# Macaron block: convolutional attention, gated expert feed-forward, dilated middle attention

A Trainium2 kernel in raw Bass, and a series of changes to it. Each change is traced through the code, then its result is given.

The kernel runs sixteen units, two passes over eight batch rows, and `walk` gives every engine the same 64 ticks per iteration with up to four units in flight at offsets `back` of 2, 1, 0 and -1. For each unit the engines normalise `f_xn`, form projections, pack split queries and keys into `Qp` and `Kp` through DRAM, run softmax attention, and then run eight experts whose gated outputs Pool adds into `yacc`. A middle attention step runs in iterations 6 to 13 and stores its result in `stream`, which the second pass reads. Engines are ordered by semaphores, most of whose waits are counted per unit through `u.count`, and a `wait` for a Python `int` of 0 or less emits nothing. Sync issues the tick-ordered loads and stores, Pool loads the expert weights and computes low parts and sums, and the vector engine gates and normalises.

## The inputs

The reference program's inputs, by name, type and shape:

~~~text
L0_attn_x: float32 [8, 512, 128]
L0_attn_Wq: float32 [128, 128]
L0_attn_bq: float32 [128]
L0_attn_Wk: float32 [128, 128]
L0_attn_bk: float32 [128]
L0_attn_Wv: float32 [128, 128]
L0_attn_bv: float32 [128]
L0_attn_Wo: float32 [128, 128]
L0_attn_bo: float32 [128]
L0_ffn_conv_w: float32 [128, 128, 3]
L0_ffn_conv_b: float32 [128]
L0_ffn_wqkv: float32 [384, 128]
L0_ffn_bqkv: float32 [384]
L0_ffn_wo: float32 [128, 128]
L0_ffn_bo: float32 [128]
L0_ffn_ln1_g: float32 [128]
L0_ffn_ln1_b: float32 [128]
L0_ffn_gate_w: float32 [128, 8]
L0_ffn_gate_b: float32 [8]
L0_ffn_w1: float32 [8, 128, 512]
L0_ffn_b1: float32 [8, 512]
L0_ffn_w2: float32 [8, 512, 128]
L0_ffn_b2: float32 [8, 128]
L0_ffn_ln2_g: float32 [128]
L0_ffn_ln2_b: float32 [128]
~~~

## The kernel

This version passes the check below. Parts that the changes do not touch are left out, as marked.

~~~python
from contextlib import ExitStack
import numpy as np
import concourse.bass as bass
from concourse import mybir
ALU = mybir.AluOpType
ACT = mybir.ActivationFunctionType
AX = mybir.AxisListType
F32 = mybir.dt.float32
F32R = mybir.dt.float32r
BF16 = mybir.dt.bfloat16
B, S, D = 8, 512, 128
H, DH = 16, 8
E, FF = 8, 512
TC = S // 128
FC = FF // 128
G, HG = 4, 4
SEG, DIL = 64, 4
EPS = 1e-5
SCALE = float(DH) ** -0.5
UNITS = 2 * B
PART_OF_ROW = ((0, 0, 0, 1, 1, 2), (0, 1, 2, 0, 1, 0))
PAIRS = len(PART_OF_ROW[0])
SCORE_ROWS = 96
MAX_ROW = 96
TWO_ONES = float(np.array([0x3F803F80], np.uint32).view(np.float32)[0])
TICKS = 64
P2_AT = 24
PV_LAG = 5
EXPERTS_AT = 112
DOWN_LAG = 7
RING = 4
GATE_RING = 4
MID_FIRST = 6
class Unit:
    def __init__(self, number, parity):
        self.n, self.parity = number, parity
    def count(self, per_unit, k):
        return per_unit * self.n + k
def wait(eng, sem, value):
    if isinstance(value, int) and value <= 0:
        return
    eng.wait_ge(sem, value)
def macaron(nc, x, Wq, bq, Wk, bk, Wv, bv, Wo, bo, conv_w, conv_b, wqkv, bqkv, wo, bo2, ln1_g, ln1_b,
            gate_w, gate_b, w1, b1, w2, b2, ln2_g, ln2_b, out):
    with ExitStack() as ctx:
        def sb(name, shape, dt=F32):
            return ctx.enter_context(nc.sbuf_tensor(name, shape, dt))
        def psum(name):
            return ctx.enter_context(nc.psum_tensor(name, [128, 512], F32))
        def sem(name):
            return ctx.enter_context(nc.semaphore(name))
# ... lines 52 to 65 left out
        NV = E * FC + 8 + E
        cols = sb("cols", [128, NV])
        (V_CONV, V_BQ, V_BK, V_G1, V_B1, V_MBQ, V_MBK, V_MBV) = range(E * FC, E * FC + 8)
        V_B2 = E * FC + 8
        names = ["bv_b", "bo_b", "g2_b", "b2_b", "mbo_b"]
        bv_b, bo_b, g2_b, b2_b, mbo_b = (sb(n, [128, D]) for n in names)
        gb_b = sb("gb_b", [128, E])
        ident, heads8 = sb("ident", [128, 128]), sb("heads8", [128, 128])
# ... lines 74 to 81 left out
        rest = sb("rest", [128, S])
        Qp, Kp = sb("Qp", [128, H, S], BF16), sb("Kp", [128, H, S], BF16)
        V = [sb(f"V{p}", [128, TC, H, DH + 1]) for p in range(2)]
        negmax = sb("negmax", [128, 2, HG * TC])
# ... lines 86 to 105 left out
        NSG = S // SEG
# ... lines 107 to 116 left out
        dram = [nc.dram_tensor(f"{n}_dram", [3, H, DH, S], BF16).ap() for n in ("q_parts", "k_parts")]
        stream = nc.dram_tensor("stream_dram", [B, S, D], F32).ap()
        gate_dram = nc.dram_tensor("gate_dram", [E, S], F32).ap()
        s = {}
        for n in """
            ld_x ld_vec ld_small ld_conv ld_qkv ld_wo ld_mid ld_bc
            zero_v k_zero pack_zero ident0 ident_ready held_dve held_sp heads0 heads1 heads_ready mask_ready g2_half
            set_vT set_cols set_cT set_ch set_cl set_qT set_qh set_ql set_oT set_mh set_ml
            set_wh set_wl
# ... lines 126 to 129 left out
            c_gate f_in e_in e_stored m_in m_in2 m_stored c_lg c_gmax c_lg2 c_eg c_gsum c_ginv c_pr c_prT c_prTs
            h_mm h_hi h_full h_lo h_lo_last y_mm y_gated y_acc
            e_T e_t e_zn e_zg e_zb e_x
            m_xn m_xT m_xh m_xl m_q m_mq m_k m_qk m_s m_max m_sc m_ex m_sum m_inv m_wt m_w m_v m_o m_out m_t
            m_x
        """.split():
            assert n not in s, n
            s[n] = sem(n)
        def col(k):
            return cols[:, k:k + 1]
        def chunk(ap, c):
            return ap[:, c * 128:(c + 1) * 128]
        def rows_of(dram, b):
            at = dram[b:b + 1] if isinstance(b, int) else dram[bass.ds(b, 1)]
            return at.rearrange("a (c p) d -> p (a c) d", p=128)
        def chunks(tile):
            return tile[:].rearrange("p (c d) -> p c d", c=TC)
        s["ld_w"] = [sem(f"ld_w{k}") for k in range(GATE_RING)]
        LAST_UNIT = UNITS - 1
        misc_uses = sorted(
            [(17 + 16 * g - TICKS * b, b, "a_m3r", 4, g + 1) for g, b in ((0, 0), (1, 0), (2, 0), (3, 1))]
            + [(44 + 16 * g - TICKS * b, b, "a_norm", 4, g + 1) for g, b in ((0, 0), (1, 0), (2, 1), (3, 1))]
            + [(31, 1, "c_cTs", 1, 1), (34, 1, "c_x1p", 1, 1), (46, 1, "c_x1f", 1, 1), (50, 1, "c_lg", 1, 1),
               (54, 1, "c_prTs", 1, 1), (55, 2, "e_t", 1, 1)]
# ... lines 154 to 159 left out
        def in_iteration(i0, back):
            if back == "mid":
                return MID_FIRST <= i0 < MID_FIRST + B
            return 0 <= i0 - back <= LAST_UNIT
        def wait_misc(pe, tick, i, i0):
            before = [(t, b, n, per, k, 0) for t, b, n, per, k in misc_uses if t < tick]
            earlier = [(t, b, n, per, k, 1) for t, b, n, per, k in misc_uses]
            for t, b, n, per, k, ago in reversed(earlier + before):
                if in_iteration(i0 - ago, b):
                    u = i - ago - (MID_FIRST if b == "mid" else b)
                    name = "a_r1" if n == "a_m3r" else n
                    wait(pe, s[name], per * u + k)
                    return
        def run(eng, iteration):
            for i in (-1, 0, 1):
                iteration(i, i % 2, i)
            for a, b in ((2, MID_FIRST), (MID_FIRST, MID_FIRST + B)):
                with eng.Fori(a, b, 2) as r:
                    iteration(r, 0, a + 2)
                    iteration(r + 1, 1, a + 3)
            for i in (14, 15, 16, 17):
                iteration(i, i % 2, i)
        def walk(i, parity, i0, unit_tick, mid_tick=None):
            for t in range(TICKS):
                if mid_tick and in_iteration(i0, "mid"):
                    mid_tick(t, Unit(i - MID_FIRST, parity), i, i0)
                for back in (2, 1, 0, -1):
                    if in_iteration(i0, back):
                        unit_tick(t + TICKS * back, Unit(i - back, (parity - back) % 2), t, i, i0)
        def staged(k):
            return gate_b128[:, k % GATE_RING, :], s["ld_w"][k % GATE_RING], 16 * (k // GATE_RING + 1)
        def split_of(k):
            if k < E:
                return [w[:, k * FF:(k + 1) * FF] for w in (w1h, w1l)]
            return [w[:, (k - E) * FC:(k - E + 1) * FC, :].rearrange("p f d -> p (f d)") for w in (w2h, w2l)]
        def is_last(T, t, i0):
            return i0 - (T - t) // TICKS == LAST_UNIT
        def wait_lo(eng, u, k, last):
            if last and k > 0:
                wait(eng, s["h_lo_last"], k)
            else:
                wait(eng, s["h_lo"], u.count(32, k))
        SPLIT_EVERY = TICKS // (2 * E)
        NM_AT = {17 + 16 * g: g for g in range(G)}
        CTX_AT = {44 + 16 * g: g for g in range(G)}
        LOADS_AT = {-16: 0, -6: 1, 9: 2, 25: 3}
        block = ctx.enter_context(nc.Block())
        @block.sync
        def _(sp):
            def load(dst, src, name):
                sp.dma_start(dst, src).then_inc(s[name], 16)
            def row(v):
                return v.rearrange("(a n) -> a n", a=1)
# ... lines 213 to 223 left out
            for k, v in enumerate((Wq, Wk, Wv)):
                load(mws[:, k, :], v, "ld_mid")
            for dst, v in ((bv_b, bqkv[2 * D:3 * D]), (bo_b, bo2), (g2_b, ln2_g),
                           (b2_b, ln2_b), (mbo_b, bo)):
                load(dst[:], v.partition_broadcast(128), "ld_bc")
            load(gb_b[:], gate_b.partition_broadcast(128), "ld_bc")
            load(mwo[:], Wo, "ld_small")
            load(gws[:], gate_w, "ld_small")
            load(stream[B // 2:], x[B // 2:], "ld_x")
            def wait_sp(sem, value):
                wait(sp, sem, value)
                sp.sem_inc(s["held_sp"], 1)
            def tick(T, u, t, i, i0):
                for k, at in ((0, 40 - TICKS), (1, 43 - TICKS)):
                    if T == at:
                        wait_sp(s["f_p3"], u.count(2, k + 1))
                        wait_sp(s["pack_in"], u.count(192 * G, 0))
                        sp.dma_start(dram[k].rearrange("a h d q -> (h d) a q"), parts[k][:]).then_inc(s["parts_out"], 16)
                if T in LOADS_AT:
                    g = LOADS_AT[T]
                    wait_sp(s["parts_out"], u.count(32, 32))
                    wait_sp(s["a_s2"], (u.n - 1) * 64 + 16 * g + 16)
                    wait_sp(s["pack_zero"], 2)
                    wait_sp(s["pack_in"], u.count(192 * G, 192 * g))
                    hs = slice(g * HG, (g + 1) * HG)
                    for k, packed in ((0, Qp), (1, Kp)):
                        for row, part in enumerate(PART_OF_ROW[k]):
                            sp.dma_start(packed[row * DH:(row + 1) * DH, hs, :],
                                         dram[k][part, hs, :, :].rearrange("h d q -> d h q"))\
                                .then_inc(s["pack_in"], 16)
                if T - 2 in NM_AT:
                    g = NM_AT[T - 2]
                    wait_sp(s["a_m3"], u.count(4, g + 1))
                    wait_sp(s["pack_zero"], 2)
                    for part in range(3):
                        sp.dma_start(Qp[MAX_ROW + part:MAX_ROW + part + 1, g * HG:(g + 1) * HG, :],
                                     m_parts[:, part, :]).then_inc(s["a_m_in"], 16)
                if T == 119:
                    wait_sp(s["c_prTs"], u.count(1, 1))
                    wait_sp(s["gate_in"], u.count(32, 0))
                    sp.dma_start(gate_dram, gateT[:]).then_inc(s["gate_out"], 16)
                for half, at in ((0, 120), (1, 151)):
                    if T == at:
                        es = slice(half * GATE_RING, (half + 1) * GATE_RING)
                        wait_sp(s["gate_out"], u.count(16, 16))
                        wait_sp(s["y_gated"], u.count(8, half * GATE_RING))
                        if i0 < 2:
                            sp.wait_ge(s["set_wl"], 2 * E)
                        wait_sp(s["gate_in"], u.count(32, 16 * half))
                        sp.dma_start(gate_b128[:], gate_dram[es].partition_broadcast(128))\
                            .then_inc(s["gate_in"], 16)
                if T == 18 - TICKS and i0 >= 0:
                    wait_sp(s["f_xT"], u.count(1, 0))
                    if i0 < MID_FIRST:
                        sp.dma_start(chunks(f_xn), rows_of(x, u.n % B)).then_inc(s["f_in"], 16)
                    else:
                        sp.wait_ge(s["ld_x"], 16)
                        wait_sp(s["m_stored"], (u.n - (B - 2)) * 16)
                        sp.dma_start(chunks(f_xn), rows_of(stream, u.n % B)).then_inc(s["f_in"], 16)
                if T == 180:
                    wait_sp(s["e_stored"], u.count(16, 0))
                    if i0 > MID_FIRST:
                        wait_sp(s["m_stored"], ended_mids(i, i0) * 16 + 16)
                    src = rows_of(x, u.n % B) if i0 < MID_FIRST else rows_of(stream, u.n % B)
                    sp.dma_start(chunks(resid), src).then_inc(s["e_in"], 16)
                if T == 191:
                    wait_sp(s["e_x"], u.count(1, 1))
                    sp.dma_start(rows_of(out, u.n % B), chunks(resid)).then_inc(s["e_stored"], 16)
            def ended_mids(i, i0):
                return i - MID_FIRST + 1 if i0 < MID_FIRST + B else B
            def mid(t, b, i, i0):
                if t == 0:
                    wait_sp(s["e_stored"], (b.n + 1) * 16)
                    wait_sp(s["m_out"], b.count(1, 0))
                    sp.dma_start(chunks(m_xn), rows_of(out, b.n % B)).then_inc(s["m_in"], 16)
                if t == 20:
                    wait_sp(s["e_stored"], (i - 2) * 16)
                    sp.dma_start(chunks(resid), rows_of(out, b.n % B)).then_inc(s["m_in2"], 16)
                if t == 30:
                    wait_sp(s["m_x"], b.count(1, 1))
                    sp.dma_start(rows_of(stream, b.n % B), chunks(resid)).then_inc(s["m_stored"], 16)
# ... lines 305 to 308 left out
        def _(pool):
            pool.memset(ident[:], 0.0).then_inc(s["ident0"], 1)
            pool.wait_ge(s["ident0"], 1)
            pool.affine_select(out=ident[:], in_=ident[:], compare_op=ALU.not_equal, fill=1.0, base=0,
                               pattern=[[-1, 128]], channel_multiplier=1).then_inc(s["ident_ready"], 1)
            pool.memset(Qp[:].bitcast(F32), 0.0).then_inc(s["pack_zero"], 1)
            pool.memset(minus_half[:], -0.5).then_inc(s["heads0"], 1)
            pool.memset(eps_t[:], EPS).then_inc(s["heads0"], 1)
            pool.memset(heads8[:], 1.0).then_inc(s["heads0"], 1)
            pool.wait_ge(s["heads0"], 3)
            blocks = heads8[:].rearrange("p (h d) -> p h d", d=DH)
            pool.affine_select(out=blocks, in_=blocks, compare_op=ALU.is_ge, fill=0.0, base=0,
                               pattern=[[-DH, H], [0, DH]], channel_multiplier=1).then_inc(s["heads1"], 1)
            pool.wait_ge(s["heads1"], 1)
            pool.affine_select(out=blocks, in_=blocks, compare_op=ALU.is_ge, fill=0.0, base=DH - 1,
                               pattern=[[DH, H], [0, DH]], channel_multiplier=-1).then_inc(s["heads_ready"], 1)
            pool.wait_ge(s["ld_bc"], 16 * 6)
            pool.tensor_scalar(g2_b[:], g2_b[:], 0.5, None, ALU.mult).then_inc(s["g2_half"], 1)
            pool.tensor_scalar(b2_b[:], b2_b[:], 0.5, None, ALU.mult).then_inc(s["g2_half"], 1)
            def load_expert(k):
                src = w1[k] if k < E else w2[k - E].rearrange("(f p) d -> p f d", p=128)
                dst, loaded, _ = staged(k)
                if k >= E:
                    dst = dst.rearrange("p (f d) -> p f d", f=FC)
                if k >= GATE_RING:
                    pool.wait_ge(s["set_wl"], k + 1 - GATE_RING)
                pool.dma_start(dst, src).then_inc(loaded, 16)
            for k in range(GATE_RING):
                load_expert(k)
            def inv_std(key, n):
                _, mv, ve, rs = ln[key]
                wait(pool, s[f"{key}_mv"], n + 1)
                pool.tensor_tensor(ve[:], mv[:, :, 1], eps_t[:], ALU.add).then_inc(s[f"{key}_ve"], 1)
                wait(pool, s[f"{key}_ve"], n + 1)
                pool.tensor_tensor(ve[:], ve[:], minus_half[:], ALU.pow).then_inc(s[f"{key}_rs"], 1)
            def per_chunk(v):
                return v[:].unsqueeze(1).to_broadcast([128, TC, D])
            def tick(T, u, t, i, i0):
                if i0 == 0 and T == t and t % SPLIT_EVERY == 0:
                    k = t // SPLIT_EVERY
                    high, low = split_of(k)
                    pool.wait_ge(s["set_wh"], k + 1)
                    pool.tensor_tensor(low, staged(k)[0], high.bitcast(F32), ALU.subtract).then_inc(s["set_wl"], 1)
                if i0 == 0 and T == t and t % SPLIT_EVERY == 1 and t // SPLIT_EVERY + GATE_RING < 2 * E:
                    load_expert(t // SPLIT_EVERY + GATE_RING)
                if T == 22 - TICKS:
                    inv_std("f", u.n)
                if T == 100:
                    inv_std("c", u.n)
                m = T - EXPERTS_AT - 1
                if 0 <= m < 64 and m % 2 == 0 and not is_last(T, t, i0):
                    n = m // 2
                    wait(pool, s["h_hi"], u.count(32, n + 1))
                    wait(pool, s["y_mm"], u.count(32, n + 1 - RING))
                    pool.tensor_tensor(hidl[:, n % RING, :], hid[:, n % 2, :], hidh[:, n % RING, :].bitcast(F32),
                                       ALU.subtract).then_inc(s["h_lo"], 1)
                m = T - EXPERTS_AT - DOWN_LAG - 7
                if 0 <= m < 64 and m % 8 == 0:
                    e = m // 8
                    wait(pool, s["y_gated"], u.count(8, e + 1))
                    wait(pool, s["y_acc"], u.count(8, e))
                    ya = yacc[u.parity]
                    pool.tensor_tensor(ya[:], ya[:], gated[:], ALU.add).then_inc(s["y_acc"], 1)
                if T == 185:
                    inv_std("e", u.n)
                if T == 187:
                    wait(pool, s["e_zn"], u.count(1, 1))
                    wait(pool, s["g2_half"], 2)
                    pool.tensor_tensor(zn[:].rearrange("p (c d) -> p c d", c=TC),
                                       zn[:].rearrange("p (c d) -> p c d", c=TC), per_chunk(g2_b), ALU.mult)\
                        .then_inc(s["e_zg"], 1)
                    wait(pool, s["e_zg"], u.count(1, 1))
                    pool.tensor_tensor(zn[:].rearrange("p (c d) -> p c d", c=TC),
                                       zn[:].rearrange("p (c d) -> p c d", c=TC), per_chunk(b2_b), ALU.add)\
                        .then_inc(s["e_zb"], 1)
            def mid(t, b, i, i0):
                if t == 4:
                    inv_std("m", b.n)
            run(pool, lambda i, p, i0: walk(i, p, i0, tick, mid))
        @block.scalar
        def _(act):
            def set_up():
                act.wait_ge(s["set_cT"], 1)
                act.activation(cwh[:].rearrange("p j o -> p (j o)"), turned_conv[:, 0:3 * D], ACT.Copy)\
                    .then_inc(s["set_ch"], 1)
                act.wait_ge(s["set_qT"], 1)
                act.activation(qkh[:].rearrange("p j o -> p (j o)"), turned_qkv[:, 0:2 * D], ACT.Copy)\
                    .then_inc(s["set_qh"], 1)
                act.wait_ge(s["set_cols"], 1)
            def tick(T, u, t, i, i0):
                if i0 == 0 and T == t and t % SPLIT_EVERY == 0:
                    k = t // SPLIT_EVERY
                    src, loaded, value = staged(k)
                    act.wait_ge(loaded, value)
                    act.activation(split_of(k)[0], src, ACT.Copy).then_inc(s["set_wh"], 1)
                if T == 26 - TICKS:
                    wait(act, s["f_xT"], u.count(1, 1))
                    wait(act, s["f_conv"], u.count(1, 0))
# ... lines 407 to 410 left out
                    if i0 < 0:
                        set_up()
                if T == 36 - TICKS:
                    wait(act, s["f_conv"], u.count(1, 1))
                    wait(act, s["f_qk"], u.count(2, 0))
                    act.activation(ch[:], misc[:], ACT.Identity, bias=col(V_CONV)).then_inc(s["f_ch"], 1)
                    wait(act, s["c_x1"], u.n - 1)
                    act.activation(conv[u.parity][:], misc[:], ACT.Identity, bias=col(V_CONV))\
                        .then_inc(s["f_c"], 1)
                for k, at, bias in ((0, 38 - TICKS, V_BQ), (1, 41 - TICKS, V_BK)):
                    if T == at:
                        wait(act, s["f_qk"], u.count(2, k + 1))
                        wait(act, s["parts_out"], u.count(32, 0))
                        act.activation(parts[k][:, 0, :], misc[:], ACT.Identity, bias=col(bias))\
                            .then_inc(s["f_p1"], 1)
                    if T == at + 1:
                        wait(act, s["f_r1"], u.count(2, k + 1))
                        act.activation(parts[k][:, 1, :], rest[:], ACT.Copy).then_inc(s["f_p2"], 1)
                        if i0 < 0 and k == 1:
                            act.wait_ge(s["ld_mid"], 48)
                            act.activation(mwh[:], mws, ACT.Copy).then_inc(s["set_mh"], 1)
# ... lines 432 to 467 left out
                m = T - EXPERTS_AT
                if 0 <= m < 64 and m % 2 == 0:
                    n = m // 2
                    wait(act, s["h_mm"], u.count(32, n + 1))
                    wait_lo(act, u, n - 1, is_last(T, t, i0))
                    act.activation(hid[:, n % 2, :], hid_ps[:], ACT.Relu, bias=col(n)).then_inc(s["h_full"], 1)
                if T == 183:
# ... lines 475 to 478 left out
            def mid(t, b, i, i0):
                if t == 8:
                    wait(act, s["m_xT"], b.count(1, 1))
                    wait(act, s["f_conv"], i + 1)
                    act.activation(mxh, misc[:], ACT.Copy).then_inc(s["m_xh"], 1)
                if t == 10:
                    wait(act, s["m_q"], b.count(1, 1))
                    act.activation(mq[:], misc[:], ACT.Identity, bias=col(V_MBQ)).then_inc(s["m_mq"], 1)
                if t == 21:
                    wait(act, s["m_sc"], b.count(1, 1))
                    act.activation(m_xn[:], m_xn[:], ACT.Exp, scale=SCALE).then_inc(s["m_ex"], 1)
            def iteration(i, p, i0):
                if i0 == 0:
                    act.wait_ge(s["set_oT"], 1)
                    act.wait_ge(s["set_ml"], 1)
                walk(i, p, i0, tick, mid)
            run(act, iteration)
        @block.vector
        def _(dve):
            for p in range(2):
                dve.memset(V[p][:], 1.0)
            for z in (xh, xl):
                dve.memset(z[:].bitcast(F32), 0.0)
            dve.memset(ctx_ps[:], 0.0).then_inc(s["zero_v"], 1)
            def set_up():
                dve.wait_ge(s["set_vT"], 1)
                dve.tensor_copy(cols[:], turned_vec[:, 0:NV]).then_inc(s["set_cols"], 1)
                dve.wait_ge(s["set_ch"], 1)
                dve.tensor_tensor(cwl[:].rearrange("p j o -> p (j o)"), turned_conv[:, 0:3 * D],
                                  cwh[:].bitcast(F32).rearrange("p j o -> p (j o)"), ALU.subtract)\
                    .then_inc(s["set_cl"], 1)
                dve.wait_ge(s["set_qh"], 1)
                dve.tensor_tensor(qkl[:].rearrange("p j o -> p (j o)"), turned_qkv[:, 0:2 * D],
                                  qkh[:].bitcast(F32).rearrange("p j o -> p (j o)"), ALU.subtract)
                dve.tensor_copy(wvT[:], turned_qkv[:, 2 * D:3 * D]).then_inc(s["set_ql"], 1)
            def set_up_rest():
                dve.wait_ge(s["set_oT"], 1)
                dve.tensor_copy(woT[:], turned_wo[:, 0:D])
                dve.wait_ge(s["set_mh"], 1)
                dve.tensor_tensor(mwl[:], mws, mwh[:].bitcast(F32), ALU.subtract).then_inc(s["set_ml"], 1)
                dve.wait_ge(s["heads_ready"], 1)
                dve.tensor_reduce(dil_mask[:], heads8[:].rearrange("p (a r d) -> p r a d", r=DIL, d=DH), AX.XY,
                                  ALU.max).then_inc(s["mask_ready"], 1)
                dve.memset(Kp[:].bitcast(F32), 0.0).then_inc(s["k_zero"], 1)
                dve.wait_ge(s["k_zero"], 1)
                dve.memset(Kp[MAX_ROW:MAX_ROW + 3].bitcast(F32), TWO_ONES).then_inc(s["pack_zero"], 1)
                dve.wait_ge(s["ld_bc"], 16 * 6)
            def moments(key, n, src):
                st, mv, _, _ = ln[key]
                for c in range(TC):
                    last = dve.bn_stats(st[:, c, :], src(c))
                last.then_inc(s[f"{key}_bn"], 1)
                wait(dve, s[f"{key}_bn"], n + 1)
                dve.sem_inc(s["held_dve"], 1)
                for c in range(TC):
                    last = dve.bn_aggr(mv[:, c, :], st[:, c, :])
                last.then_inc(s[f"{key}_mv"], 1)
            def normalise(key, n, dst, src, done):
                _, mv, rs, _ = ln[key]
                wait(dve, s[f"{key}_rs"], n + 1)
                for c in range(TC):
                    last = dve.tensor_scalar(chunk(dst, c), src(c), mv[:, c, 0:1], rs[:, c:c + 1],
                                             ALU.subtract, ALU.mult)
                last.then_inc(s[done], 1)
            def tick(T, u, t, i, i0):
                m = T - EXPERTS_AT - 1
                if 0 <= m < 64 and m % 2 == 0:
                    n = m // 2
                    wait(dve, s["h_full"], u.count(32, n + 1))
                    wait(dve, s["y_mm"], u.count(32, n + 1 - RING))
                    dve.tensor_copy(hidh[:, n % RING, :], hid[:, n % 2, :]).then_inc(s["h_hi"], 1)
                    if is_last(T, t, i0):
                        wait(dve, s["h_hi"], u.count(32, n + 1))
                        dve.tensor_tensor(hidl[:, n % RING, :], hid[:, n % 2, :],
                                          hidh[:, n % RING, :].bitcast(F32), ALU.subtract).then_inc(s["h_lo_last"], 1)
                m = T - EXPERTS_AT - DOWN_LAG - 6
                if 0 <= m < 64 and m % 8 == 0:
                    e = m // 8
                    wait(dve, s["y_mm"], u.count(32, 4 * e + 4))
                    wait(dve, s["gate_in"], u.count(32, 16 * (e // GATE_RING + 1)))
                    wait(dve, s["y_acc"], u.count(8, e))
                    dve.scalar_tensor_tensor(out=gated[:], in0=y_ps[:], scalar=col(V_B2 + e),
                                             in1=gate_b128[:, e % GATE_RING, :], op0=ALU.add, op1=ALU.mult)\
                        .then_inc(s["y_gated"], 1)
                if T == 184:
                    wait(dve, s["e_t"], u.count(1, 1))
                    moments("e", u.n, lambda c: chunk(zn, c))
                if T == 186:
                    normalise("e", u.n, zn, lambda c: chunk(zn, c), "e_zn")
                if T == 190:
                    wait(dve, s["e_zb"], u.count(1, 1))
                    wait(dve, s["e_in"], u.count(16, 16))
                    dve.tensor_tensor(resid[:], resid[:], zn[:], ALU.add).then_inc(s["e_x"], 1)
                if 0 <= T < 64:
                    h, qc = divmod(T, TC)
                    g = h // HG
# ... lines 575 to 589 left out
                if T in CTX_AT:
# ... lines 591 to 596 left out
                    dve.tensor_tensor(ctxs[:, :, g * HG:(g + 1) * HG, :], turned[:, :, :, 0:DH],
                                      rden[:].unsqueeze(3).to_broadcast([128, TC, HG, DH]), ALU.mult)\
                        .then_inc(s["a_norm"], 1)
                if T == 98:
# ... lines 601 to 611 left out
                if T == 110:
                    wait(dve, s["c_x1h"], u.count(1, 1))
                    wait(dve, s["e_T"], u.n - 1)
                    dve.tensor_scalar(yacc[u.parity][:], misc[:], col(V_G1), col(V_B1), ALU.mult, ALU.add)\
                        .then_inc(s["c_x1f"], 1)
                if T == 111:
# ... lines 618 to 630 left out
                if T == 116:
# ... lines 632 to 636 left out
                    dve.tensor_tensor(gate[u.parity][:], eg[:], ginv[:].unsqueeze(2).to_broadcast([128, TC, E]),
                                      ALU.mult).then_inc(s["c_pr"], 1)
                if T == 21 - TICKS:
                    wait(dve, s["f_in"], u.count(16, 16))
                    moments("f", u.n, lambda c: chunk(f_xn, c))
                if T == 23 - TICKS:
                    normalise("f", u.n, f_xn, lambda c: chunk(f_xn, c), "f_xn")
                if T == 26 - TICKS:
                    wait(dve, s["f_xh"], u.count(1, 1))
                    dve.tensor_tensor(xl[:, 1:S + 1], misc[:], xh[:, 1:S + 1].bitcast(F32), ALU.subtract)\
                        .then_inc(s["f_xl"], 1)
                    if i0 < 0:
                        set_up()
                if T == 36 - TICKS:
                    wait(dve, s["f_c"], u.count(1, 1))
                    dve.scalar_tensor_tensor(out=cl[:], in0=misc[:], scalar=col(V_CONV),
                                             in1=ch[:].bitcast(F32), op0=ALU.add, op1=ALU.subtract)\
                        .then_inc(s["f_cl"], 1)
                for k, at, bias in ((0, 38 - TICKS, V_BQ), (1, 41 - TICKS, V_BK)):
                    if T == at:
                        wait(dve, s["f_p1"], u.count(2, k + 1))
                        wait(dve, s["f_p3"], u.count(2, k))
                        dve.scalar_tensor_tensor(out=rest[:], in0=misc[:], scalar=col(bias),
                                                 in1=parts[k][:, 0, :], op0=ALU.add, op1=ALU.subtract)\
                            .then_inc(s["f_r1"], 1)
                    if T == at + 1:
                        wait(dve, s["f_p2"], u.count(2, k + 1))
                        dve.tensor_tensor(parts[k][:, 2, :], rest[:], parts[k][:, 1, :], ALU.subtract)\
                            .then_inc(s["f_p3"], 1)
                        if i0 < 0 and k == 1:
                            set_up_rest()
                if T == 58 - TICKS:
                    wait(dve, s["f_v"], u.count(1, 1))
                    wait(dve, s["a_pv"], (u.n - 1) * 16)
# ... lines 671 to 674 left out
            def by_offset(ap):
                return ap.rearrange("p (n s r) -> p n r s", n=NSG, r=DIL)
            def over_steps(v):
                return v[:].unsqueeze(3).to_broadcast([128, NSG, DIL, SEG // DIL])
            def mid(t, b, i, i0):
# ... lines 680 to 687 left out
                if t == 14:
                    wait(dve, s["m_k"], b.count(1, 1))
                    wait(dve, s["m_mq"], b.count(1, 1))
                    dve.scalar_tensor_tensor(out=mq[:], in0=misc[:], scalar=col(V_MBK), in1=mq[:],
                                             op0=ALU.add, op1=ALU.mult).then_inc(s["m_qk"], 1)
                if t == 20:
                    wait(dve, s["m_s"], b.count(1, 1))
# ... lines 695 to 698 left out
                if t == 22:
# ... lines 700 to 705 left out
                    dve.tensor_tensor(mwt[:], minv[:], dil_mask[:].unsqueeze(1).to_broadcast([128, NSG, DIL]),
                                      ALU.mult).then_inc(s["m_wt"], 1)
                if t == 22:
                    wait(dve, s["m_wt"], b.count(1, 1))
                    dve.tensor_tensor(by_offset(m_xn[:]), by_offset(m_xn[:]), over_steps(mwt), ALU.mult)\
                        .then_inc(s["m_w"], 1)
                if t == 23:
                    wait(dve, s["m_v"], b.count(1, 1))
                    wait(dve, s["m_w"], b.count(1, 1))
                    dve.scalar_tensor_tensor(out=m_xn[:], in0=misc[:], scalar=col(V_MBV), in1=m_xn[:],
                                             op0=ALU.add, op1=ALU.mult).then_inc(s["m_o"], 1)
                if t == 27:
                    wait(dve, s["m_out"], b.count(1, 1))
# ... lines 719 to 728 left out
        def _(pe):
            def three(dst, hi, lo, rhi, rlo, start=True, stop=True):
                pe.matmul(dst, hi, rhi, start=start, stop=False)
                pe.matmul(dst, hi, rlo, start=False, stop=False)
                return pe.matmul(dst, lo, rhi, start=False, stop=stop)
            def set_up():
                pe.wait_ge(s["ld_vec"], 16 * (E + 8))
                pe.transpose(turned_vec[:, 0:NV], vec_rows, ident[0:NV, 0:NV]).then_inc(s["set_vT"], 1)
                pe.wait_ge(s["ld_conv"], 16)
                for j in range(3):
                    last = pe.transpose(turned_conv[:, j * D:(j + 1) * D], conv_raw[:, :, j], ident[:])
                last.then_inc(s["set_cT"], 1)
                pe.wait_ge(s["ld_qkv"], 16)
                for j in range(3):
                    last = pe.transpose(turned_qkv[:, j * D:(j + 1) * D], wqkv_raw[:, j, :], ident[:])
                last.then_inc(s["set_qT"], 1)
                pe.wait_ge(s["ld_wo"], 16)
                pe.transpose(turned_wo[:, 0:D], wo_raw, ident[:]).then_inc(s["set_oT"], 1)
                pe.wait_ge(s["ld_small"], 32)
                pe.wait_ge(s["set_ql"], 1)
            pe.wait_ge(s["ident_ready"], 1)
            def tick(T, u, t, i, i0):
                p = u.parity
                if T == 26 - TICKS:
                    wait_misc(pe, t, i, i0)
                    wait(pe, s["f_xn"], u.count(1, 1))
# ... lines 755 to 757 left out
                    if i0 < 0:
                        set_up()
                if T == 36 - TICKS:
                    wait_misc(pe, t, i, i0)
                    wait(pe, s["f_xl"], u.count(1, 1))
# ... lines 763 to 765 left out
                    last.then_inc(s["f_conv"], 1)
                for k, at in ((0, 38 - TICKS), (1, 41 - TICKS)):
                    if T == at:
                        wait_misc(pe, t, i, i0)
                        wait(pe, s["f_cl"], u.count(1, 1))
                        three(misc[:], qkh[:, k, :], qkl[:, k, :], ch[:], cl[:]).then_inc(s["f_qk"], 1)
                if T == 58 - TICKS:
                    wait_misc(pe, t, i, i0)
                    wait(pe, s["f_c"], u.count(1, 1))
# ... lines 775 to 819 left out
                if T == 183:
                    wait_misc(pe, t, i, i0)
                    wait(pe, s["y_acc"], u.count(8, 8))
                    for c in range(TC):
                        last = pe.transpose(chunk(misc, c), chunk(yacc[p], c), ident[:])
                    last.then_inc(s["e_T"], 1)
                if P2_AT <= T < P2_AT + 64:
# ... lines 827 to 831 left out
                    wait(pe, s["a_exp"], u.count(64, k - 1))
                    pe.matmul(score2[k % 2][:], Kp[:, g * HG + j, kc * 128:(kc + 1) * 128],
                              Qp[:, g * HG + j, :], start=True, stop=True).then_inc(s["a_s2"], 1)
                if 0 <= T < 64:
# ... lines 836 to 839 left out
                    pe.matmul(score1[T % 2][:], Qp[0:SCORE_ROWS, h, qc * 128:(qc + 1) * 128],
                              Kp[0:SCORE_ROWS, h, :], start=True, stop=True).then_inc(s["a_s1"], 1)
                k = T - P2_AT - PV_LAG
                if 0 <= k < 64 and k % HG == 0:
# ... lines 844 to 866 left out
                if 0 <= m < 64 and m % 2 == 0:
                    n = m // 2
                    e, f = divmod(n, FC)
                    wait_lo(pe, u, n + 1, is_last(T, t, i0))
                    if f == 0:
                        wait(pe, s["y_gated"], u.count(8, e))
# ... lines 873 to 899 left out
_INS = ["L0_attn_x", "L0_attn_Wq", "L0_attn_bq", "L0_attn_Wk", "L0_attn_bk", "L0_attn_Wv", "L0_attn_bv",
# ... lines 901 to 903 left out
def kernel(**inputs):
    import concourse.bacc as bacc
    from concourse.bass_utils import run_bass_kernel_spmd
    nc = bacc.Bacc("TRN2", target_bir_lowering=False, num_devices=1)
    arrays, args = {}, []
    for name in _INS:
        a = np.ascontiguousarray(inputs[name])
        arrays[f"in_{name}"] = a
        args.append(nc.dram_tensor(f"in_{name}", a.shape, mybir.dt.from_np(a.dtype), kind="ExternalInput").ap())
    args.append(nc.dram_tensor("out", (B, S, D), F32, kind="ExternalOutput").ap())
    macaron(nc, *args)
    return run_bass_kernel_spmd(nc, [arrays], core_ids=[0]).results[0]["out"]
~~~

## The check

Each version is built for the chip and then run in the instruction-level simulator with its race detector on. The run must end, and the outputs must be finite and agree with the reference within bounds. A version can fail by a data race (a PSUM bank conflict among them), a semaphore race, a deadlock, NaN or inf, wrong values, a read of memory that it has not written, or a refusal by the build. The simulator fills memory that was never written with NaN and refuses most reads of bytes that still belong to an earlier tile.

## Change 1, to the kernel above

~~~diff
--- before.py
+++ after.py
@@ -243,7 +243,7 @@
                     g = LOADS_AT[T]
                     wait_sp(s["parts_out"], u.count(32, 32))
                     wait_sp(s["a_s2"], (u.n - 1) * 64 + 16 * g + 16)
-                    wait_sp(s["pack_zero"], 2)
+                    wait_sp(s["pack_zero"], 1)
                     wait_sp(s["pack_in"], u.count(192 * G, 192 * g))
                     hs = slice(g * HG, (g + 1) * HG)
                     for k, packed in ((0, Qp), (1, Kp)):
@@ -254,15 +254,15 @@
                 if T - 2 in NM_AT:
                     g = NM_AT[T - 2]
                     wait_sp(s["a_m3"], u.count(4, g + 1))
-                    wait_sp(s["pack_zero"], 2)
+                    wait_sp(s["pack_zero"], 1)
                     for part in range(3):
                         sp.dma_start(Qp[MAX_ROW + part:MAX_ROW + part + 1, g * HG:(g + 1) * HG, :],
                                      m_parts[:, part, :]).then_inc(s["a_m_in"], 16)
-                if T == 119:
+                if T == 118:
                     wait_sp(s["c_prTs"], u.count(1, 1))
                     wait_sp(s["gate_in"], u.count(32, 0))
                     sp.dma_start(gate_dram, gateT[:]).then_inc(s["gate_out"], 16)
-                for half, at in ((0, 120), (1, 151)):
+                for half, at in ((0, 119), (1, 150)):
                     if T == at:
                         es = slice(half * GATE_RING, (half + 1) * GATE_RING)
                         wait_sp(s["gate_out"], u.count(16, 16))
@@ -272,7 +272,7 @@
                         wait_sp(s["gate_in"], u.count(32, 16 * half))
                         sp.dma_start(gate_b128[:], gate_dram[es].partition_broadcast(128))\
                             .then_inc(s["gate_in"], 16)
-                if T == 18 - TICKS and i0 >= 0:
+                if T == 18 - TICKS:
                     wait_sp(s["f_xT"], u.count(1, 0))
                     if i0 < MID_FIRST:
                         sp.dma_start(chunks(f_xn), rows_of(x, u.n % B)).then_inc(s["f_in"], 16)
~~~

The change lowers two sync-engine waits on `pack_zero` from 2 to 1, moves the gate transfers one tick earlier, and drops `i0 >= 0` from the `f_xn` load. Two things are to be checked: whether both `Qp` and `Kp` are fully initialised before the packing DMAs write them, and whether `f_in` receives exactly one 16-count load per unit, matching `u.count(16, 16)`.

`pack_zero` receives one increment from Pool's memset of `Qp` and one from `dve.memset(Kp[MAX_ROW:MAX_ROW + 3].bitcast(F32), TWO_ONES)`. The second sits in `set_up_rest()`, after unit 0's second `f_p3` and a wait for Pool's `heads_ready`, so the first count is Pool's. At T = -16 sync holds `parts_out` 32, which that `f_p3` releases, and a wait for 1 passes with `Kp` possibly uncleared. The packing DMAs are unordered with the memset. This is a fault, at t = 48 of iteration -1.

`f_in` breaks earlier, at t = 18. `u.n` is `i + 1` there, so under `i0 >= 0` the branch serves units 1 to 15, and the passing kernel's unit 0 takes its 16 from a load outside it. Unit 0 is now loaded twice. The new load's `wait_sp(s["f_xT"], u.count(1, 0))` asks for 0 and emits no wait, so nothing holds its write of `f_xn` behind the `bn_stats` reads that the first 16 admits. That is a data race on `f_xn`. The `Kp` packing comes later because `parts_out` depends on those statistics.

Verdict: it fails with a data race.

Result: the version failed with a data race.

~~~text
RaceCondition: Single-core race (core 0)
WRITE(f_xn) without proper synchronization with prior op READ(f_xn) which is DVE instruction #6, but this WRITE is only synchronized with DVE instructions through #0. The current op is SDMA packets on HWDGE queue of SP (qSPDynamicHW) engines 0,1,2,3,4,5,6,7,8,9,10,11,12,13,14,15 (#32 on engine 0).
Prior Instruction I-7116 : DVE BNStats wait:S[f_in]>=16 out=[dt.float32@f_st_set:[[24, 128], [1, 6]]] in=[dt.float32@f_xn_set:[[512, 128], [1, 128]]] 
Current Instruction I-86 :  SP DMACopy out=[dt.float32@f_xn_set:[[512, 128], [128, 4], [1, 128]]] in=[dt.float32@in_L0_attn_x_set:[[128, 128], [16384, 4], [1, 128]]] queue=qSPDynamicHW mode=Copy oob_is_err=True cce_op=AluOpType.bypass single_packet=False ant_dge_precooked=True  update:S[f_in]+=16
~~~

## Change 2, to the kernel above

~~~diff
--- before.py
+++ after.py
@@ -27,7 +27,7 @@
 P2_AT = 24
 PV_LAG = 5
 EXPERTS_AT = 112
-DOWN_LAG = 7
+DOWN_LAG = 6
 RING = 4
 GATE_RING = 4
 MID_FIRST = 6
@@ -353,6 +353,10 @@
                     load_expert(t // SPLIT_EVERY + GATE_RING)
                 if T == 22 - TICKS:
                     inv_std("f", u.n)
+                    if i0 < 0:
+                        pool.wait_ge(s["ld_bc"], 16 * 6)
+                        pool.tensor_scalar(g2_b[:], g2_b[:], 0.5, None, ALU.mult).then_inc(s["g2_half"], 1)
+                        pool.tensor_scalar(b2_b[:], b2_b[:], 0.5, None, ALU.mult).then_inc(s["g2_half"], 1)
                 if T == 100:
                     inv_std("c", u.n)
                 m = T - EXPERTS_AT - 1
@@ -500,6 +504,9 @@
             for z in (xh, xl):
                 dve.memset(z[:].bitcast(F32), 0.0)
             dve.memset(ctx_ps[:], 0.0).then_inc(s["zero_v"], 1)
+            dve.memset(Kp[:].bitcast(F32), 0.0).then_inc(s["k_zero"], 1)
+            dve.wait_ge(s["k_zero"], 1)
+            dve.memset(Kp[MAX_ROW:MAX_ROW + 3].bitcast(F32), TWO_ONES).then_inc(s["pack_zero"], 1)
             def set_up():
                 dve.wait_ge(s["set_vT"], 1)
                 dve.tensor_copy(cols[:], turned_vec[:, 0:NV]).then_inc(s["set_cols"], 1)
@@ -519,9 +526,6 @@
                 dve.wait_ge(s["heads_ready"], 1)
                 dve.tensor_reduce(dil_mask[:], heads8[:].rearrange("p (a r d) -> p r a d", r=DIL, d=DH), AX.XY,
                                   ALU.max).then_inc(s["mask_ready"], 1)
-                dve.memset(Kp[:].bitcast(F32), 0.0).then_inc(s["k_zero"], 1)
-                dve.wait_ge(s["k_zero"], 1)
-                dve.memset(Kp[MAX_ROW:MAX_ROW + 3].bitcast(F32), TWO_ONES).then_inc(s["pack_zero"], 1)
                 dve.wait_ge(s["ld_bc"], 16 * 6)
             def moments(key, n, src):
                 st, mv, _, _ = ln[key]
~~~

The change sets `DOWN_LAG` to 6, adds a halving of `g2_b` and `b2_b` to Pool's `tick`, and moves the `Kp` memsets to the start of the vector program. Two things are to be checked: whether every wait tied to `DOWN_LAG` can still be met in each engine's program order, and whether `g2_b` and `b2_b` are scaled by 0.5 exactly once before use.

`DOWN_LAG` stands in the vector engine's `m = T - EXPERTS_AT - DOWN_LAG - 6` and in Pool's `m = T - EXPERTS_AT - DOWN_LAG - 7`, so expert e is gated at T = 124 + 8e and accumulated at T = 125 + 8e. Gating awaits `y_acc` e, given at 117 + 8e, and `y_mm` 4e + 4. The last down product in that count, n = 4e + 3, awaits `wait_lo` n + 1, given at 113 + 2n = 119 + 8e, and the expert's first product, where `f == 0`, awaits `y_gated` e, given at 116 + 8e. All of these precede 124 + 8e, so these waits can be met.

Pool's preamble multiplies `g2_b` and `b2_b` by 0.5 after `pool.wait_ge(s["ld_bc"], 16 * 6)`, and the diff keeps those lines. The inserted lines multiply both by 0.5 again at t = 22 of iteration -1. Each buffer then holds 0.25 of its loaded values.

`g2_half` reaches 4, so the wait for 2 at T = 187 passes. Pool scales and shifts `zn` with the quartered vectors, and `resid` gains half of the intended term in every unit: the outputs are finite and wrong.

Verdict: it gives wrong values.

Result: the version gave wrong values.

~~~text
output 0 (8, 512, 128): relative error 3.503e-01 (under 2e-2 is asked for); farthest at (6, 247, 26): -3.962761878967285 for -7.278087615966797
~~~

## Change 3, to the kernel above

~~~diff
--- before.py
+++ after.py
@@ -27,7 +27,7 @@
 P2_AT = 24
 PV_LAG = 5
 EXPERTS_AT = 112
-DOWN_LAG = 7
+DOWN_LAG = 6
 RING = 4
 GATE_RING = 4
 MID_FIRST = 6
@@ -322,9 +322,6 @@
             pool.wait_ge(s["heads1"], 1)
             pool.affine_select(out=blocks, in_=blocks, compare_op=ALU.is_ge, fill=0.0, base=DH - 1,
                                pattern=[[DH, H], [0, DH]], channel_multiplier=-1).then_inc(s["heads_ready"], 1)
-            pool.wait_ge(s["ld_bc"], 16 * 6)
-            pool.tensor_scalar(g2_b[:], g2_b[:], 0.5, None, ALU.mult).then_inc(s["g2_half"], 1)
-            pool.tensor_scalar(b2_b[:], b2_b[:], 0.5, None, ALU.mult).then_inc(s["g2_half"], 1)
             def load_expert(k):
                 src = w1[k] if k < E else w2[k - E].rearrange("(f p) d -> p f d", p=128)
                 dst, loaded, _ = staged(k)
@@ -353,6 +350,10 @@
                     load_expert(t // SPLIT_EVERY + GATE_RING)
                 if T == 22 - TICKS:
                     inv_std("f", u.n)
+                    if i0 < 0:
+                        pool.wait_ge(s["ld_bc"], 16 * 6)
+                        pool.tensor_scalar(g2_b[:], g2_b[:], 0.5, None, ALU.mult).then_inc(s["g2_half"], 1)
+                        pool.tensor_scalar(b2_b[:], b2_b[:], 0.5, None, ALU.mult).then_inc(s["g2_half"], 1)
                 if T == 100:
                     inv_std("c", u.n)
                 m = T - EXPERTS_AT - 1
@@ -500,6 +501,9 @@
             for z in (xh, xl):
                 dve.memset(z[:].bitcast(F32), 0.0)
             dve.memset(ctx_ps[:], 0.0).then_inc(s["zero_v"], 1)
+            dve.memset(Kp[:].bitcast(F32), 0.0).then_inc(s["k_zero"], 1)
+            dve.wait_ge(s["k_zero"], 1)
+            dve.memset(Kp[MAX_ROW:MAX_ROW + 3].bitcast(F32), TWO_ONES).then_inc(s["pack_zero"], 1)
             def set_up():
                 dve.wait_ge(s["set_vT"], 1)
                 dve.tensor_copy(cols[:], turned_vec[:, 0:NV]).then_inc(s["set_cols"], 1)
@@ -519,9 +523,6 @@
                 dve.wait_ge(s["heads_ready"], 1)
                 dve.tensor_reduce(dil_mask[:], heads8[:].rearrange("p (a r d) -> p r a d", r=DIL, d=DH), AX.XY,
                                   ALU.max).then_inc(s["mask_ready"], 1)
-                dve.memset(Kp[:].bitcast(F32), 0.0).then_inc(s["k_zero"], 1)
-                dve.wait_ge(s["k_zero"], 1)
-                dve.memset(Kp[MAX_ROW:MAX_ROW + 3].bitcast(F32), TWO_ONES).then_inc(s["pack_zero"], 1)
                 dve.wait_ge(s["ld_bc"], 16 * 6)
             def moments(key, n, src):
                 st, mv, _, _ = ln[key]
~~~

The change sets `DOWN_LAG` to 6, moves Pool's halving of `g2_b` and `b2_b` into `tick`, and moves the `Kp` memsets to the start of the vector program. Two things are to be checked: whether `h_lo`, `y_mm`, `y_gated` and `y_acc` waits form no cycle under the new tick order, and whether the relocated initialisations run once, after their inputs and before their readers.

With `DOWN_LAG` 6, the vector engine gates expert e at T = 124 + 8e and Pool accumulates it at 125 + 8e. `y_gated` e + 1 awaits `y_acc` e, given at 117 + 8e, and `y_mm` 4e + 4, whose last product awaits `h_lo` 4e + 4 from 119 + 8e; expert e's first product awaits `y_gated` e from 116 + 8e. Low part n and the vector engine's copy to `hidh`, both at 113 + 2n, await `y_mm` n - 3; that product needs a low part from 105 + 2n and a gating no later than 108 + 2n. `y_acc` awaits a gating one tick before it. Gating also awaits `gate_in` from sync's 120 and 151, before 124 and 156, and the load at 151 awaits `y_gated` 4 from 148. Each of these waits points to earlier work, so they close no cycle.

`T == 22 - TICKS` with `i0 < 0` holds only in iteration -1, so the halving runs once, after `ld_bc` 96, which is six loads of 16. Its reader at T = 187 is later on Pool and awaits `g2_half` 2.

The `Kp` memsets need no input. `k_zero` 1 puts the clear before rows 96 to 98, and `pack_zero` still totals 2, one for `Qp` and one for `Kp`. The packing DMAs await 2 and write only rows 0 to 47.

Verdict: it passes the check.

Result: the version passed the check.
